# A change to a kernel

A Trainium2 kernel in raw Bass. Each change is traced through the code before it is run; then its result is given, and at the end why.

## The inputs

The reference program's inputs, by name, type and shape:

~~~text
x: float32 [6250, 256]
src: int32 [106250]
dst: int32 [106250]
L0_gnn_W: float32 [256, 256]
L0_gnn_att_src: float32 [8, 32]
L0_gnn_att_dst: float32 [8, 32]
L0_gnn_bias: float32 [256]
L0_gnn_gamma: float32 [256]
L0_gnn_beta: float32 [256]
L0_ffn_Wr: float32 [256, 8]
L0_ffn_br: float32 [8]
L0_ffn_ln_g: float32 [8, 256]
L0_ffn_ln_b: float32 [8, 256]
L0_ffn_W1: float32 [8, 256, 1024]
L0_ffn_b1: float32 [8, 1024]
L0_ffn_W2: float32 [8, 1024, 256]
L0_ffn_b2: float32 [8, 256]
~~~

## The kernel

This version passes the check below. Parts that the changes do not touch are left out, as marked.

~~~python
from contextlib import ExitStack
import numpy as np
import concourse.bass as bass
from concourse import mybir
ALU = mybir.AluOpType
ACT = mybir.ActivationFunctionType
AX = mybir.AxisListType
F32 = mybir.dt.float32
I32 = mybir.dt.int32
F16 = mybir.dt.float16
BF16 = mybir.dt.bfloat16
U8 = mybir.dt.uint8
P = 128
# ... lines 14 to 25 left out
def build_gnn_moe(nc, x, src, dst, W, att_src, att_dst, bias, gamma, beta,
                  Wr, br, ln_g, ln_b, W1, b1, W2, b2, out):
    N, D = x.shape
    HEADS, DH = att_src.shape
    E = src.shape[0]
    NE, _, HID = W1.shape
# ... lines 32 to 35 left out
    ET = ceil_div(E, P)
    SLOT_GROUPS = ceil_div(ET + NT, P)
    SLOTS_UP = SLOT_GROUPS * P
    EB = 8
    SLOTS = ceil_div(ET + NT - 1, EB) * EB
    BATCHES = SLOTS // EB
    USED = ET + NT - 1
    assert ET + 1 <= SLOTS_UP and SLOTS <= SLOTS_UP and SLOTS - ET <= NT and SLOTS - USED < EB
    ROW = D + HEADS
# ... lines 45 to 56 left out
    node_table = nc.dram_tensor("node_table", (N, ROW), F32, kind="Internal").ap()
# ... lines 58 to 64 left out
    with ExitStack() as ctx:
# ... lines 66 to 137 left out
        GB = 4
        early_b = early.at
        gather_ring = early.take("gather_ring", [P, GB, EB, ROW])
        OHB = 3
        onehot = early.take("onehot", [P, OHB, EB, P])
        onehotT = early.take("onehotT", [P, 2, EB * P], BF16)
        dst_row = early.take("dst_row", [P, 2, EB * P], U8)
        zbuf = early.take("zbuf", [P, 2, EB, HEADS])
        picked = early.take("picked", [P, 2, EB, PICK])
# ... lines 147 to 198 left out
        NG = 7
# ... lines 200 to 323 left out
        def sync_stage1(e):
# ... lines 325 to 334 left out
            def store(pair):
                n, k = pair[0], len(pair)
                r = rows_of(pair[-1])
                rows, table = acc[0:r, n, :], node_table[n * P:(n + k - 1) * P + r, :]
                if k == 2:
                    rows, table = acc[:, n:n + 2, :], table.rearrange("(k p) d -> p k d", p=P)
                e.wait_ge(rows_kept, 2 * pair[-1] + 1)
                e.dma_start(table, rows).then_inc(table_written, 16)
# ... lines 343 to 363 left out
        def scalar_loads(e):
            e.dma_start(w_ext[:, :, 0:D], W.rearrange("(k p) n -> p k n", p=P)).then_inc(w_loaded, 16)
            for i, a in enumerate((att_src, att_dst)):
                e.dma_start(att_rows[:, i, :], a.rearrange("h d -> (h d)").rearrange("(a n) -> a n", a=1)
                            .broadcast_to([P, D])).then_inc(w_loaded, 16)
# ... lines 369 to 372 left out
        def scalar_stage1(e):
            e.wait_ge(vector_const, EPS_MADE)
            for n in range(NT + 4):
# ... lines 376 to 392 left out
                g, which = divmod(n - LISTS_AT - 17, 2)
# ... lines 394 to 403 left out
        def pool_stage1(e):
            for n in range(NT + 4):
                i = n - LISTS_AT - 11
                if 0 <= i < SLOTS_KEPT:
                    g, which = divmod(i, 2)
# ... lines 409 to 421 left out
        def vector_slot_step(e, n):
# ... lines 423 to 450 left out
            if 0 <= i < SLOTS_KEPT:
                g, which = divmod(i, 2)
# ... lines 453 to 462 left out
            if 0 <= i < SLOTS_KEPT:
                g, which = divmod(i, 2)
# ... lines 465 to 475 left out
        def vector_stage1(e):
            def fold():
# ... lines 478 to 482 left out
                e.tensor_reduce(w_ext[:, :, D:D + PICK].rearrange("p k (i h) -> p k i h", i=2),
                                w_att[:, :, :, :].rearrange("p k i (h d) -> p k i h d", d=DH), AX.X, ALU.add
# ... lines 485 to 526 left out
            vector_order.of(e.tensor_tensor(own[:, :, :], a_dst_ap, max_all[:, 0:1, :].broadcast_to([P, NT, HEADS]),
# ... lines 528 to 536 left out
        def vector_starts_acc(e):
# ... lines 538 to 553 left out
            e.scalar_tensor_tensor(x_logit[:, :, :], sd_again[:, :].rearrange("p (n a) -> p n a", a=1).broadcast_to([P, NT, NE]),
# ... lines 555 to 559 left out
            for g in range(GROUPS):
                rows = acc[:, g * NG:(g + 1) * NG, 0:D].rearrange("p n (h d) -> p n h d", d=DH)
                e.tensor_tensor(rows, rows, own_weights[:, g * NG:(g + 1) * NG, :].rearrange("p n (h a) -> p n h a", a=1)
                                .broadcast_to([P, NG, HEADS, DH]), ALU.mult).then_inc(acc_started, 1)
# ... lines 564 to 630 left out
        def max_loads(e):
# ... lines 632 to 636 left out
            with e.Fori(0, ET) as i:
                e.wait_ge(m_sems["free"], i + 1)
                for to, of in ((m_col[:, 0:1], src_pad[bass.ds(i, 1), :].rearrange("a p -> p a")),
                               (m_col[:, 1:2], dst_pad[bass.ds(i, 1), :].rearrange("a p -> p a")),
                               (m_col[:, 2:3], flat[bass.ds(i * P + 1, P)].rearrange("(p a) -> p a", a=1)),
                               (m_row[0:HEADS, 0, :], dst_pad[bass.ds(i, 1), :].broadcast_to([HEADS, P])),
                               (m_row[0:HEADS, 1, :],
                                flat[bass.ds(i * P + 1, P)].rearrange("(a p) -> a p", a=1).broadcast_to([HEADS, P]))):
# ... lines 645 to 662 left out
        def max_turns(e):
            with e.Fori(0, ET) as i:
                e.wait_ge(m_sems["gathered"], (i + 1) * 16)
                e.sem_inc(m_sems["passed"], 1)
                e.transpose(bank[5][0:HEADS, 0:P], m_rows[:, D:ROW], ident[:, :]).then_inc(m_sems["turned"], 1)
                e.wait_ge(m_sems["scanned"], i + 1)
                e.sem_inc(m_sems["passed"], 1)
                e.transpose(bank[6][:, 0:HEADS], m_scan[0:HEADS, :], ident[0:HEADS, 0:HEADS]
                            ).then_inc(m_sems["back"], 1)
        def max_scans(e):
            e.memset(m_carry[0:HEADS, :], FAR_BELOW).then_inc(m_sems["order"], 1)
            e.memset(m_reset[0:HEADS, P:P + 1], 0.0).then_inc(m_sems["order"], 1)
            e.tensor_single_scalar(spare_row[:, :], part[:, :], float(NT * P), ALU.add).then_inc(m_sems["order"], 1)
            START, STEPS = 3, 12
            e.wait_ge(m_sems["order"], START)
            with e.Fori(0, ET) as i:
                done = [0]
                def step(made):
                    made.then_inc(m_sems["order"], 1)
                    done[0] += 1
                    e.wait_ge(m_sems["order"], i * STEPS + START + done[0])
                e.wait_ge(m_sems["loads"], (i + 1) * 16 * M_LOADS)
                step(e.tensor_copy(m_reset[0:HEADS, 0:1], m_reset[0:HEADS, P:P + 1]))
                step(e.tensor_copy(m_row_f[0:HEADS, :, :], m_row[0:HEADS, :, :]))
                step(e.tensor_tensor(m_reset[0:HEADS, 1:1 + P], m_row_f[0:HEADS, 0, :], m_row_f[0:HEADS, 1, :],
                                     ALU.not_equal))
                step(e.tensor_single_scalar(m_scan[0:HEADS, :], m_reset[0:HEADS, 0:P], FAR_BELOW, ALU.mult))
                step(e.tensor_copy(m_to_f[:, 0:2], m_col[:, 1:3]))
                step(e.tensor_tensor(m_to_f[:, 2:3], m_to_f[:, 0:1], m_to_f[:, 1:2], ALU.not_equal))
                step(e.scalar_tensor_tensor(m_to_f[:, 3:4], m_to_f[:, 0:1], spare_row[:, 0:1], m_to_f[:, 2:3],
                                            ALU.subtract, ALU.mult))
                step(e.tensor_tensor(m_to_f[:, 3:4], m_to_f[:, 3:4], spare_row[:, :], ALU.add))
                step(e.tensor_copy(m_to[:, 0:1], m_to_f[:, 3:4]))
                e.wait_ge(m_sems["turned"], i + 1)
                step(e.tensor_tensor_scan(m_scan[0:HEADS, :], m_scan[0:HEADS, :], bank[5][0:HEADS, 0:P],
                                          m_carry[0:HEADS, 0:1], ALU.add, ALU.max))
                step(e.tensor_copy(m_carry[0:HEADS, :], m_scan[0:HEADS, P - 1:P]))
                e.sem_inc(m_sems["scanned"], 1)
                e.wait_ge(m_sems["back"], i + 1)
                step(e.tensor_copy(m_out[:, :], bank[6][:, 0:HEADS]))
                e.sem_inc(m_sems["ready"], 1)
                assert done[0] == STEPS
            at = ET * STEPS + START
            e.wait_ge(m_sems["fetched"], 16)
            e.tensor_tensor(own2[:, :, :], m_table[:, :, :], acc[:, 0:NT, D:ROW], ALU.max).then_inc(m_sems["order"], 1)
            e.wait_ge(m_sems["order"], at + 1)
            e.tensor_tensor(own[:, :, :], a_dst_ap, own2[:, :, :], ALU.add).then_inc(m_sems["order"], 1)
            e.wait_ge(m_sems["order"], at + 2)
            e.scalar_tensor_tensor(shift_ap, own[:, :, :], NEG_SLOPE, own[:, :, :], ALU.mult, ALU.max
                                   ).then_inc(m_sems["order"], 1)
            e.wait_ge(m_sems["order"], at + 3)
        TOP_EXP = 14
        SW1, SH, SW2 = range(3)
        def power(e, out_, in_, scalar, op):
            e.wait_ge(vector_order.sem, vector_order.n)
            vector_order.of(e.tensor_single_scalar(out_, in_, scalar, op))
        def vector_powers(e, which, c, bound):
            ex_, sc_, un_ = (t[:, which, c] for t in (exponent, scale, unscale))
            power(e, ex_.bitcast(F32), bound, 1e-30, ALU.max)
            power(e, ex_, ex_, 23, ALU.arith_shift_right)
            e.wait_ge(vector_order.sem, vector_order.n)
            vector_order.of(e.tensor_scalar(sc_, ex_, -1, 254 + TOP_EXP, ALU.mult, ALU.add))
            power(e, un_, ex_, -TOP_EXP, ALU.add)
            power(e, sc_, sc_, 23, ALU.arith_shift_left)
            e.wait_ge(vector_order.sem, vector_order.n)
            return e.tensor_single_scalar(un_, un_, 23, ALU.arith_shift_left)
        def scale_of(which, ee):
            return scale[:, which, ee:ee + 1].bitcast(F32)
        gathered = [sem(f"gathered{b}") for b in range(GB)]
        onehot_made, onehotT_made, picks_done, scored, weighed, messages, summed, added = (
            sem(n) for n in ("onehot_made", "onehotT_made", "picks_done", "scored", "weighed", "messages", "summed", "added"))
# ... lines 734 to 740 stand in the diff
        tile_regs = {}
        w1_loaded, w2_loaded = sem("w1_loaded"), sem("w2_loaded")
        w1_bias_done, w1_max_made, w1_top_made, w1_scaled, w1_hi_made, w1_lo_made = (
            sem(n) for n in ("w1_bias_done", "w1_max_made", "w1_top_made", "w1_scaled", "w1_hi_made", "w1_lo_made"))
        w2_max_made, w2_top_made, w2_scaled, w2_hi_made, w2_lo_made = (
            sem(n) for n in ("w2_max_made", "w2_top_made", "w2_scaled", "w2_hi_made", "w2_lo_made"))
        w2_stored = [sem(f"w2_stored{i}") for i in range(2)]
        HALF = HID // 2
        PIECES = 2 * KD
        PIECE2 = KH * D // PIECES
        W1_AT, W2_AT, W_STEPS = GB, GB + 6, 12
        MEASURE_AT, TOP_AT, HI_AT = 2, 8, 8
        assert PIECES < W2_AT - W1_AT and PIECES < W_STEPS - (W2_AT - W1_AT)
        W_AT = EB * 3 * PICK
        B1_AT = W_AT + EB * HEADS
        assert W2_AT + NE * W_STEPS + 1 < BATCHES
        def w1_step(b):
            return divmod(b - W1_AT, W_STEPS) if b >= W1_AT else (-1, -1)
        def w2_step(b):
            return divmod(b - W2_AT, W_STEPS) if b >= W2_AT else (-1, -1)
        def w1_piece(i):
            k, h = divmod(i, 2)
            return k, slice(h * HALF, (h + 1) * HALF)
        def w2_piece(i):
            return slice(i * PIECE2, (i + 1) * PIECE2)
        def gain_of(k):
            return vecs[:, NE * KH:NE * (KH + KD)].rearrange("p (x c) -> p x c", c=KD)[:, :, k]
        def sync_w1(e, b):
            ee, step = w1_step(b)
            if step == 0 and ee < NE:
                if ee == 0:
                    e.wait_ge(acc_started, GROUPS)
                    e.wait_ge(edges_padded, EDGES_PADDED)
                    e.wait_ge(slots_kept, SLOTS_KEPT)
                    e.wait_ge(pick_split, 1)
                    e.wait_ge(blanks_written, BLANKS_WRITTEN)
                else:
                    e.wait_ge(w1_lo_made, PIECES * ee)
                    e.wait_ge(w1_hi_made, PIECES * ee)
                    e.wait_ge(w1_bias_done, ee)
                e.dma_start(w1_stage[:, :, :], W1[ee].rearrange("(k p) h -> p k h", p=P)).then_inc(w1_loaded, 16)
        def sync_w2(e, b):
            ee, step = w2_step(b)
            if step < 0:
                return
            i = step - HI_AT - 1
            if 0 <= i < PIECES - 1 and ee < NE:
                store_w2(e, ee, i)
            if step == 0:
                if ee:
                    store_w2(e, ee - 1, PIECES - 1)
                if ee < NE:
                    if ee:
                        e.wait_ge(w2_hi_made, PIECES * ee)
                        e.wait_ge(w2_lo_made, PIECES * ee)
                    e.dma_start(w2_stage[:, :].rearrange("p (c d) -> p c d", d=D),
                                W2[ee].rearrange("(c p) d -> p c d", p=P)).then_inc(w2_loaded, 16)
        def store_w2(e, ee, i):
            e.wait_ge(w2_hi_made, PIECES * ee + i + 1)
            e.wait_ge(w2_lo_made, PIECES * ee + i + 1)
            e.dma_start(w2_split[ee, :, :, w2_piece(i)], w2_out[:, i % 2, :, :]).then_inc(w2_stored[i % 2], 16)
        def wait_w2_stored(e, count):
            for i in range(2):
                if count[i]:
                    e.wait_ge(w2_stored[i], 16 * count[i])
        W2_STORED = (NE * PIECES // 2, NE * PIECES // 2)
        def pool_weights(e, b):
            ee, step = w1_step(b)
            if step == TOP_AT and ee < NE:
                e.wait_ge(w1_max_made, ee + 1)
# ... lines 811 to 913 left out
            h = step - MEASURE_AT
            if 0 <= h < 2:
                if h == 0:
                    e.wait_ge(w2_loaded, 16 * (ee + 1))
                vector_order.of(e.tensor_reduce(piece_max[:, KD + h:KD + h + 1],
                                                w2_stage[:, h * KH * D // 2:(h + 1) * KH * D // 2], AX.X, ALU.max,
                                                apply_absolute_value=True))
                if h == 1:
                    e.wait_ge(vector_order.sem, vector_order.n)
                    e.tensor_reduce(w2_max[:, ee:ee + 1], piece_max[:, KD:KD + 2], AX.X, ALU.max).then_inc(w2_max_made, 1)
            if step == TOP_AT:
                e.wait_ge(w2_top_made, ee + 1)
                vector_powers(e, SW2, slice(ee, ee + 1), w2_top[:, ee:ee + 1]).then_inc(w2_scaled, 1)
            if HI_AT < step < HI_AT + PIECES:
                vector_w2_lo(e, ee, step - HI_AT - 1)
        def tiles(g):
            return slice(g * NG, (g + 1) * NG)
        def slots_in(b):
            return range(b * EB, min((b + 1) * EB, USED))
        def final_at(g):
            return ET + (g + 1) * NG - 1
        def load_tiles(e, b):
            _, values = nc.values_load_multi_w_load_instructions(
                node_tile_row[0:1, b * EB:(b + 1) * EB], engines=[e.engine], min_val=0, max_val=NT,
                skip_runtime_bounds_check_because=IN_RANGE)
            tile_regs[e.engine, b] = values
        def pool_first_edges(e):
            e.wait_ge(slots_kept, SLOTS_KEPT)
            e.wait_ge(slot_keys_made, KEYS_MADE)
            e.wait_ge(rows_written, 16 * SLOT_GROUPS)
            e.wait_ge(table_written, TABLE_WRITTEN)
            pool_edges(e, range(GB))
        def pool_edges(e, batches):
            for b in batches:
                pool_weights(e, b)
                if b >= GB:
                    e.wait_ge(summed, (b - GB + 1) * EB)
                for j, s in enumerate(slots_in(b)):
                    e.indirect_dma_start(
                        out=gather_ring[:, b % GB, j, :], out_offset=None, in_=node_table,
                        in_offset=bass.IndirectOffsetOnAxis(ap=src_slot[:, s:s + 1], axis=0)
                    ).then_inc(gathered[b % GB], 16)
        def pick_bank(b):
            return bank[PICKS[b % 2]][:, 0:W_AT].rearrange("p (j i c) -> p j c i", i=3, c=PICK)
        def weights(b):
            return bank[PICKS[b % 2]][:, W_AT:W_AT + EB * HEADS].rearrange("p (j h) -> p j h", h=HEADS)
        def vector_edges(e):
            def add(b, j):
                s = b * EB + j
                e.wait_ge(summed, s + 1)
                if s:
                    e.wait_ge(added, s)
                a = acc[:, bass.ds(tile_regs[e.engine, b][j], 1), :]
                e.tensor_tensor(a, a, bank[AGG[s % len(AGG)]][:, 0:ROW].rearrange("p (a c) -> p a c", a=1), ALU.add
                                ).then_inc(added, 1)
            def sum_picks(b):
                e.wait_ge(picks_done, b + 1)
                vector_order.of(e.tensor_reduce(picked[:, b % 2, :, :], pick_bank(b), AX.X, ALU.add))
                vector_w1_bias(e, b)
            def score(b):
                e.wait_ge(gathered[b % GB], 16 * (EB * (b // GB) + len(slots_in(b))))
                e.wait_ge(vector_order.sem, vector_order.n)
                if b:
                    e.wait_ge(weighed, 2 * b)
                vector_order.of(e.tensor_tensor(zbuf[:, 0, :, :], gather_ring[:, b % GB, :, D:ROW],
                                                picked[:, b % 2, :, 0:HEADS], ALU.add))
                e.wait_ge(vector_order.sem, vector_order.n)
                vector_order.of(e.scalar_tensor_tensor(zbuf[:, 1, :, :], zbuf[:, 0, :, :], NEG_SLOPE,
                                                       zbuf[:, 0, :, :], ALU.mult, ALU.max))
                e.wait_ge(vector_order.sem, vector_order.n)
                vector_order.of(e.tensor_tensor(zbuf[:, 0, :, :], zbuf[:, 1, :, :], picked[:, b % 2, :, HEADS:PICK],
# ... lines 985 to 999 stand in the diff
                e.wait_ge(vector_order.sem, vector_order.n)
                rows = acc[:, tiles(g), 0:D].rearrange("p n (h d) -> p n h d", d=DH)
                e.tensor_tensor(rows, rows, acc[:, tiles(g), D:ROW].rearrange("p n (h a) -> p n h a", a=1)
                                .broadcast_to([P, NG, HEADS, DH]), ALU.mult).then_inc(normalised, 1)
            def divide_final(done):
                while divided[0] < GROUPS and final_at(divided[0]) <= done:
# ... lines 1006 to 1032 stand in the diff
            def picks(b):
# ... lines 1034 to 1040 stand in the diff
                                    onehotT[:, b % 2, j * P:(j + 1) * P],
                                    pick_parts[:, bass.ds(tile_regs[e.engine, b][j], 1), :, :]
                                    .rearrange("p a i c -> p (a i c)"), start=True, stop=True)
                made.then_inc(picks_done, 1)
            e.wait_ge(rows_kept, 2 * NT)
            e.wait_ge(slot_keys_made, KEYS_MADE)
            e.wait_ge(vector_const, PICK_ZERO)
            e.wait_ge(pick_split, 1)
# ... lines 1049 to 1067 stand in the diff
                e.wait_ge(scalar_order.sem, scalar_order.n)
                e.activation(of, of, ACT.Relu, bias=ones[:, 0:1], scale=-2.0).then_inc(sem_, 1)
            def make_onehotT(b):
                e.wait_ge(dst_row_loaded[b % 2], 16 * (b // 2 + 1))
                if b >= 2:
                    e.wait_ge(picks_done, b - 1)
                one_where_zero(onehotT[:, b % 2, :], e.activation(onehotT[:, b % 2, :], dst_row[:, b % 2, :], ACT.Abs,
                                                                  bias=minus_one_up[:, :]), onehotT_made)
            def make_onehot(b):
                if b >= OHB:
                    e.wait_ge(summed, (b - OHB + 1) * EB)
                for j in range(EB):
                    s = b * EB + j
                    made = e.activation(onehot[:, b % OHB, j, :], iota_free[:, :], ACT.Abs, bias=neg_dst[:, s:s + 1])
                one_where_zero(onehot[:, b % OHB, :, :], made, onehot_made)
            e.wait_ge(vector_const, MINUS_ONE_UP)
            make_onehotT(0)
            make_onehotT(1)
            e.wait_ge(slots_kept, SLOTS_KEPT)
            make_onehot(0)
            for b in range(BATCHES):
                if b == 1:
                    e.wait_ge(x_logit_made, 1)
                    e.dma_start(x_logits, x_logit[:, :, :].rearrange("p n e -> p (n e)")).then_inc(x_logit_stored, 16)
                if b == 4:
# ... lines 1093 to 1099 stand in the diff
                    make_onehotT(b + 2)
                scalar_w1(e, b)
                scalar_w2(e, b)
                if b + 1 < BATCHES:
                    make_onehot(b + 1)
        def sync_edges(e):
            def load_row(b):
                if b >= 2:
                    e.wait_ge(onehotT_made, b - 1)
                e.dma_start(dst_row[:, b % 2, :],
                            dst_rows[b * EB:(b + 1) * EB, :].rearrange("(a j) p -> a (j p)", a=1).broadcast_to([P, EB * P])
                            ).then_inc(dst_row_loaded[b % 2], 16)
            e.wait_ge(rows_written, 16 * SLOT_GROUPS)
            for b in range(3):
                load_row(b)
            for b in range(BATCHES + 2):
                sync_w1(e, b)
                sync_w2(e, b)
                if b + 3 < BATCHES:
                    load_row(b + 3)
        stage3_rows = sem("stage3_rows")
        STAGE3_ROWS = 16 * 5
        chunk_turned, chunk_kept, chunk_measured = (sem(n) for n in ("chunk_turned", "chunk_kept", "chunk_measured"))
        var_known, shift_unit_made, shift_spread, shift_split, scale_unit_made = (
            sem(n) for n in ("var_known", "shift_unit_made", "shift_spread", "shift_split", "scale_unit_made"))
        sd_made, below_made, iotas_made = (sem(n) for n in ("sd_made", "below_made", "iotas_made"))
        IOTAS = 19
        x_again = [sem(f"x_again{i}") for i in range(RB)]
        resid_made = sem("resid_made")
        X_AGAIN = [16 * (1 if rows_of((g + 1) * NG - 1) == P else 3) for g in range(GROUPS)]
        x1_stored = [sem(f"x1_stored{i}") for i in range(3)]
        STORED = [16 * (1 if rows_of((g + 1) * NG - 1) == P else 2) for g in range(GROUPS)]
        ROWS_STORED = sum(STORED[1:])
        def wait_x_again(e, g):
            e.wait_ge(x_again[g % RB], sum(X_AGAIN[g % RB:g + 1:RB]))
        def wait_stored(e, g):
            e.wait_ge(x1_stored[g % 3], sum(STORED[g % 3:g + 1:3]))
        x1_scaled, x1_made, logits_kept = sem("x1_scaled"), sem("x1_made"), sem("logits_kept")
        var_made, sd1_made, var2_made, sd2_made, gains_made = (
            sem(n) for n in ("var_made", "sd1_made", "var2_made", "sd2_made", "gains_made"))
        rows_made = sem("rows_made")
        rows_stored = [sem(f"x_rows_stored{i}") for i in range(2)]
        logits_shifted, exps_made, chosen_made, ranked, totals_done = (
            sem(n) for n in ("logits_shifted", "exps_made", "chosen_made", "ranked", "totals_done"))
        meta_made, meta_stored = sem("meta_made"), sem("meta_stored")
        hots_made, hots_used, idx_made, experts_known = (
            sem(n) for n in ("hots_made", "hots_used", "idx_made", "experts_known"))
        w2_ready, b2_loaded = sem("w2_ready"), sem("b2_loaded")
        RANK, TOT, LIST = 5, 6, 7
        TURNS = (PICKS, (0, 1), (3, 4))
        TURN_RING, X1_RING, SPREAD = len(TURNS), 6, 6
        RESID_AHEAD, LATE_AT = 24, 16
        HALVES = (slice(0, 4 * NG), slice(4 * NG, NT))
        def wait_edges(e):
            e.wait_ge(added, USED)
            e.wait_ge(summed, USED)
            e.wait_ge(weighed, 2 * BATCHES)
            e.wait_ge(w1_lo_made, PIECES * NE)
            e.wait_ge(w2_lo_made, PIECES * NE)
            wait_w2_stored(e, W2_STORED)
        def wait_x1(e, g):
            e.wait_ge(x1_made, (g + 1) * NG)
        def across(ap, n):
            return ap.bitcast(F32).rearrange("p (x a) -> p x a", a=1).broadcast_to([P, NE, n])
        def chain(e, made):
            vector_order.of(made)
            e.wait_ge(vector_order.sem, vector_order.n)
        def vector_columns(e):
            e.wait_ge(vector_order.sem, vector_order.n)
            chain(e, e.scalar_tensor_tensor(h_bound[:, :], w1_top[:, :, 0], float(D), w1_top[:, :, 1], ALU.mult, ALU.add))
            vector_order.of(vector_powers(e, SH, slice(0, NE), h_bound[:, :]))
# ... lines 1171 to 1175 left out
            vector_order.of(e.tensor_copy(expert_cols[:, :, HS_COL:HS_COL + 1], across(scale[:, SH, :], 1)))
            vector_order.of(e.tensor_tensor(expert_cols[:, :, Y_COL:Y_COL + 1], across(unscale[:, SH, :], 1),
                                            across(unscale[:, SW2, :], 1), ALU.mult))
        def scalar_stage3_loads(e):
            wait_edges(e)
            for to, of in ((bias_col, bias), (gamma_col, gamma), (beta_col, beta)):
                e.dma_start(to, of.rearrange("(k p) -> p k", p=P), allow_slow_non_contiguous=True).then_inc(stage3_rows, 16)
            e.wait_ge(x_logit_stored, 16)
            e.dma_start(prob[:, :, :].rearrange("p n e -> p (n e)"), x_logits).then_inc(stage3_rows, 16)
            e.dma_start(br_row[:, :], br.rearrange("(a n) -> a n", a=1).broadcast_to([P, NE])).then_inc(stage3_rows, 16)
        def scalar_resid(e, n):
            g = n // NG
            if n % NG == 0:
                wait_x_again(e, g)
            e.activation(r_ring[:, g % RB, n % NG, :], r_ring[:, g % RB, n % NG, :], ACT.Identity,
                         bias=x_shift[:, n:n + 1], scale=rstd[:, n:n + 1]).then_inc(resid_made, 1)
        def tiles_in(c):
            return range(c * CHUNK, min((c + 1) * CHUNK, NT))
        def chunk_bank(c, k):
            return bank[TURNS[c % TURN_RING][k]]
        def vector_norm(e):
            wait_edges(e)
            def measure(c):
                e.wait_ge(chunk_turned, c + 1)
                nodes = sum(rows_of(n) for n in tiles_in(c))
                for k in range(KD):
                    e.bn_stats(feat[:, k, c, :], chunk_bank(c, k)[:, 0:nodes]).then_inc(chunk_measured, 1)
            for c in range(CHUNKS):
                measure(c)
            e.wait_ge(chunk_measured, KD * CHUNKS)
            for k in range(KD):
                vector_order.of(e.bn_aggr(agg[:, 0, k, :], feat[:, k, 0:WHOLE, :].rearrange("p c i -> p (c i)")))
                vector_order.of(e.bn_aggr(agg[:, 1, k, :], feat[:, k, WHOLE, :]))
            e.wait_ge(vector_order.sem, vector_order.n)
            few = LAST / N
            mean0, var0, mean1, var1 = (agg[:, i, :, j] for i in range(2) for j in range(2))
            chain(e, e.tensor_tensor(gap_col, mean0, mean1, ALU.subtract))
            vector_order.of(e.scalar_tensor_tensor(gap2_col, gap_col, few * (1.0 - few), gap_col, ALU.mult, ALU.mult))
            chain(e, e.scalar_tensor_tensor(mean_col, gap_col, -few, mean0, ALU.mult, ALU.add))
            chain(e, e.scalar_tensor_tensor(var_col, var0, 1.0 - few, gap2_col, ALU.mult, ALU.add))
            e.scalar_tensor_tensor(var_col, var1, few, var_col, ALU.mult, ALU.add).then_inc(var_known, 1)
            e.wait_ge(stage3_rows, STAGE3_ROWS)
            chain(e, e.tensor_tensor(back_col, mean_col, bias_col, ALU.add))
            chain(e, e.tensor_tensor(back_col, bias_col, back_col, ALU.subtract))
            chain(e, e.memset(part_rows[:, :], 0.0))
            for at in (0, 32, 64):
                vector_order.of(e.memset(part_rows[at:at + 1, :], 1.0))
            e.wait_ge(iotas_made, IOTAS)
            e.tensor_single_scalar(valid[:, :], tok[:, :], float(N), ALU.is_lt)
            chain(e, e.tensor_scalar(below[:, :], iota_free[:, :], part[:, 0:1], None, ALU.is_gt))
            e.tensor_tensor(tok16[:, :], tok_in_block[:, 0:NT], valid[:, :], ALU.mult).then_inc(below_made, 1)
            e.wait_ge(sd_made, 1)
            chain(e, e.reciprocal(scale_col, sd_col))
            chain(e, e.tensor_tensor(scale_col, scale_col, gamma_col, ALU.mult))
            chain(e, e.tensor_tensor(shift_col, back_col, scale_col, ALU.mult))
            chain(e, e.tensor_tensor(shift_col, shift_col, beta_col, ALU.add))
            for k in range(KD):
                e.tensor_scalar(shifted_unit[:, k, :], unit[:, k, :], shift_col[:, k:k + 1], None, ALU.mult
                                ).then_inc(shift_unit_made, 1)
            for k in range(KD):
                e.tensor_scalar(scaled_unit[:, k, :], unit[:, k, :], scale_col[:, k:k + 1], None, ALU.mult
                                ).then_inc(scale_unit_made, 1)
            e.wait_ge(shift_spread, 1)
            spread = bank[SPREAD][:, 0:ACROSS]
            chain(e, e.tensor_copy(shift_parts[:, :], spread))
            chain(e, e.tensor_tensor(shift_rest[:, :], spread, shift_parts[:, :], ALU.subtract))
            e.tensor_copy(shift_parts[32:64, :], shift_rest[32:64, :]).then_inc(shift_split, 1)
            chain(e, e.tensor_copy(shift_parts[64:P, :], shift_rest[64:P, :]))
            e.tensor_tensor(shift_parts[64:P, :], shift_rest[64:P, :], shift_parts[64:P, :], ALU.subtract
                            ).then_inc(shift_split, 1)
        def tensor_norm(e):
# ... lines 1247 to 1253 stand in the diff
                    e.wait_ge(chunk_kept, KD * (c - TURN_RING + 1))
                for k in range(KD):
                    for n in tiles_in(c):
                        made = e.transpose(chunk_bank(c, k)[:, n % CHUNK * P:(n % CHUNK + 1) * P], acc[:, n, k * P:(k + 1) * P],
                                           ident[:, :])
                made.then_inc(chunk_turned, 1)
            e.wait_ge(shift_unit_made, KD)
            e.matmul(bank[SPREAD][:, 0:ACROSS], ones[:, :], shifted_unit[:, 0, :], start=True, stop=False)
            e.matmul(bank[SPREAD][:, 0:ACROSS], ones[:, :], shifted_unit[:, 1, :], start=False, stop=True
                     ).then_inc(shift_spread, 1)
        def scalar_norm(e):
            def keep(c):
                at = tiles_in(c)
                for k in range(KD):
                    e.wait_ge(chunk_measured, KD * c + k + 1)
                    e.activation(acc[:, at[0]:at[-1] + 1, k * P:(k + 1) * P],
                                 chunk_bank(c, k)[:, 0:len(at) * P].rearrange("p (n m) -> p n m", m=P), ACT.Copy
                                 ).then_inc(chunk_kept, 1)
            e.activation(sd_col, ones[:, 0:KD], ACT.Sqrt)
            for c in range(CHUNKS):
                keep(c)
            e.wait_ge(var_known, 1)
            e.activation(sd_col, var_col, ACT.Sqrt, bias=eps[:, :]).then_inc(sd_made, 1)
            for n in range(RESID_AHEAD):
                scalar_resid(e, n)
        def pool_iotas(e):
            wait_edges(e)
            def iota(ap, pattern, base, step):
                e.iota(ap, pattern, base=base, channel_multiplier=step, allow_small_or_imprecise_dtypes=True
                       ).then_inc(iotas_made, 1)
            iota(iota_e[:, :, :], [[0, NT], [1, NE]], -NE, 0)
            iota(tok[:, :], [[P, NT]], 0, 1)
            iota(tok_in_block[:, :], [[0, BLOCKS], [P, 2 * NG]], 1, 1)
            iota(list_off[:, :, :], [[2 * NG * P, BLOCKS], [0, FT]], 0, 0)
            iota(blank_at[:, :], [[0, 1]], N + 1, 1)
            iota(slot_tile[:, 0:PAIRS_F], [[2, PAIRS_F]], 0, 0)
            iota(slot_tile[:, PAIRS_F:FS], [[1, SINGLES]], 2 * PAIRS_F, 0)
            iota(slot_odd[:, 0:PAIRS_F], [[1, PAIRS_F]], 0, 0)
            iota(slot_odd[:, PAIRS_F:FS], [[1, SINGLES]], 2 * PAIRS_F, 0)
            iota(iota_lane[:, :, :], [[1, P], [0, NG]], 0, 0)
            iota(iota_tile[:, :, :], [[1, FT], [0, NG]], 0, 0)
            e.memset(unit[:, :, :], 0.0).then_inc(iotas_made, 1)
            e.memset(same[:, :, :], 1.0).then_inc(iotas_made, 1)
            e.memset(meta[:, :, :], 0.0).then_inc(iotas_made, 1)
            e.wait_ge(iotas_made, 14)
            for k in range(KD):
                e.tensor_copy(unit[:, k, k * (P + NE):k * (P + NE) + P], ident[:, :]).then_inc(iotas_made, 1)
                e.tensor_copy(unit[:, k, P:P + NE], wrc[:, k, :]).then_inc(iotas_made, 1)
            e.memset(same[:, :, 0:1], 0.0).then_inc(iotas_made, 1)
        def x1_bank(n):
            return bank[n % X1_RING]
        def by_half(ap):
            return ap.rearrange("p (k m) -> p k m", m=P)
        def vector_x1(e):
            def x1(n):
                g = n // NG
                e.wait_ge(resid_made, n + 1)
                e.wait_ge(x1_scaled, n + 1)
                both = x1_bank(n)[:, 0:KD * (P + NE)].rearrange("p (k m) -> p k m", m=P + NE)[:, :, 0:P]
                e.tensor_tensor(by_half(acc[:, n, 0:D]), both, by_half(r_ring[:, g % RB, n % NG, :]), ALU.add
                                ).then_inc(x1_made, 1)
            def stats(n):
                e.wait_ge(x1_made, n + 1)
                vector_order.of(e.bn_stats(bn6[:, n, :], acc[:, n, 0:D]))
            def tt(o, a, b, op):
                return vector_order.of(e.tensor_tensor(o, a, b, op))
            def join():
                e.wait_ge(vector_order.sem, vector_order.n)
            def variances(h):
                t = HALVES[h]
                m0, v0, m1, v1 = (bn6[:, t, i] for i in (1, 2, 4, 5))
# ... lines 1325 to 1366 left out
            vector_order.of(e.tensor_tensor(pr, pr, rs1[:, :].rearrange("p (n a) -> p n a", a=1).broadcast_to([P, NT, NE]),
                                            ALU.mult))
            gains(1)
        def vector_route(e):
            def per_tile(ap):
                return ap.rearrange("p (n a) -> p n a", a=1).broadcast_to([P, NT, NE])
            def per_expert(ap):
                return ap.rearrange("p (a h) -> p a h", a=1).broadcast_to([P, NT, NE])
# ... lines 1375 to 1384 left out
            for c, best in enumerate((w0, w1)):
# ... lines 1386 to 1449 left out
            def for_hot(of, n):
                return of.rearrange("p (a n) -> p a n", a=1).broadcast_to([P, n, NG])
            e.wait_ge(rows_stored[0], 16)
            for i in range(TOP * GROUPS):
                g, c = divmod(i, TOP)
# ... lines 1455 to 1475 left out
            def slots_of(cum):
                return cum.rearrange("p (a h) -> p a h", a=1).broadcast_to([P, FS, NE])
            def along(ap):
                return ap.rearrange("p (s a) -> p s a", a=1).broadcast_to([P, FS, NE])
# ... lines 1480 to 1491 left out
        def tensor_stage3(e):
# ... lines 1493 to 1509 left out
            for i in range(TOP * GROUPS):
                b, at = divmod(i, 2 * TOP)
# ... lines 1512 to 1517 left out
        def scalar_stage3(e):
# ... lines 1519 to 1532 left out
            def rows(g):
# ... lines 1534 to 1546 left out
            for g in range(2):
                rows(g)
            e.wait_ge(logits_shifted, 1)
            e.activation(top[:, 0, :], top[:, 0, :], ACT.Exp).then_inc(exps_made, 1)
            for g in range(2, GROUPS):
                rows(g)
# ... lines 1553 to 1557 left out
            e.dma_start(b2_all[:, :, :].rearrange("p e d -> p (e d)"),
                        b2.rearrange("e d -> (e d)").rearrange("(a n) -> a n", a=1).broadcast_to([P, NE * D])
# ... lines 1560 to 1620 left out
        def load_experts(e, s):
            hi = min(s + EL, FS)
            _, values = nc.values_load_multi_w_load_instructions(
# ... lines 1624 to 1705 left out
        def tensor_ffn(e):
# ... lines 1707 to 1717 left out
            def hidden(s):
# ... lines 1719 to 1723 left out
                for h in range(2):
# ... lines 1725 to 1727 left out
                    for c in range(KH // 2):
                        to = bank[HB[2 * h + c // 2]][:, c % 2 * PW:c % 2 * PW + w]
                        at = (h * KH // 2 + c) * P
                        for k in range(KD):
                            for n, (m, x_) in enumerate(((w1_hi, k), (w1_hi, KD + k), (w1_lo, k))):
# ... lines 1733 to 1735 left out
            def output(s):
# ... lines 1737 to 1742 left out
                for i in range(width(s)):
                    ts = slice(i * P, (i + 1) * P)
                    for c in range(KH):
                        if i == 0 and c % (KH // 2) == 0:
                            e.wait_ge(hidden_split, 2 * s + 2 * c // KH + 1)
                        for n, (a, b) in enumerate(((hid_hi, 0), (hid_hi, 1), (hid_lo, 0))):
# ... lines 1749 to 1818 left out
        def _(e):
# ... lines 1820 to 1825 left out
        def _(e):
# ... lines 1827 to 1830 left out
            pool_edges(e, range(GB, BATCHES))
# ... lines 1832 to 1834 left out
        def _(e):
# ... lines 1836 to 1843 left out
        def _(e):
# ... lines 1845 to 1853 left out
        def _(e):
# ... lines 1855 to 1879 left out
~~~

## The check

Each version is built for the chip and then run in the instruction-level simulator with its race detector on. The run must end, and the outputs must be finite and agree with the reference within bounds. A version can fail by a data race, a semaphore race, a deadlock, NaN or inf, wrong values, a read of memory that it has not written, or a refusal by the build. The simulator fills memory that was never written with NaN and refuses most reads of bytes that still belong to an earlier tile.

## Change 1, to the kernel above

~~~diff
--- before.py
+++ after.py
@@ -734,7 +734,7 @@
         normalised = sem("normalised")
         dst_row_loaded = [sem(f"dst_row_loaded{i}") for i in range(2)]
         scalar_order = Order(sem("scalar_order"))
-        AGG = (0, 1, 3, 4)
+        AGG, ADDS_BEHIND = (0, 1, 3, 4), 3
         PICKS = (2, 7)
         idle_bank, IDLE_PRODUCTS = bank[5], 16
         gained = bank[6]
@@ -985,15 +985,17 @@
                                                 ALU.max))
                 e.wait_ge(vector_order.sem, vector_order.n)
                 e.tensor_tensor(zbuf[:, 1, :, :], zbuf[:, 1, :, :], zbuf[:, 0, :, :], ALU.subtract).then_inc(scored, 1)
-            def message(b):
-                rows = gather_ring[:, b % GB, :, 0:D].rearrange("p j (h d) -> p j h d", d=DH)
-                e.wait_ge(weighed, 2 * b + 1)
-                e.tensor_tensor(rows, rows, weights(b).rearrange("p j (h a) -> p j h a", a=1)
-                                .broadcast_to([P, EB, HEADS, DH]), ALU.mult).then_inc(messages, 1)
-            def adds(b):
-                load_tiles(e, b)
-                for j in range(len(slots_in(b))):
-                    add(b, j)
+            def message(b, j):
+                row = gather_ring[:, b % GB, j, 0:D].rearrange("p (h d) -> p h d", d=DH)
+                if j == 0:
+                    e.wait_ge(weighed, 2 * b + 1)
+                e.tensor_tensor(row, row, weights(b)[:, j, :].rearrange("p (h a) -> p h a", a=1)
+                                .broadcast_to([P, HEADS, DH]), ALU.mult).then_inc(messages, 1)
+            def messages_and_adds(b):
+                for j, s in enumerate(slots_in(b)):
+                    message(b, j)
+                    if s >= ADDS_BEHIND:
+                        add(*divmod(s - ADDS_BEHIND, EB))
             def divide(g):
                 e.wait_ge(added, final_at(g))
                 vector_order.of(e.reciprocal(acc[:, tiles(g), D:ROW], acc[:, tiles(g), D:ROW]))
@@ -1006,27 +1008,23 @@
                     divide(divided[0])
                     divided[0] += 1
             divided = [0]
-            LAST_B = BATCHES - 1
             e.wait_ge(acc_started, GROUPS)
             sum_picks(0)
-            for b in range(LAST_B):
+            for b in range(BATCHES):
+                load_tiles(e, b)
                 score(b)
                 vector_w1(e, b)
                 vector_w2(e, b)
-                sum_picks(b + 1)
-                message(b)
-                if b:
-                    divide_final((b - 1) * EB)
-                    adds(b - 1)
-            adds(LAST_B - 1)
-            score(LAST_B)
-            message(LAST_B)
-            divide_final(LAST_B * EB)
-            adds(LAST_B)
+                if b + 1 < BATCHES:
+                    sum_picks(b + 1)
+                messages_and_adds(b)
+                divide_final(slots_in(b)[-1] + 1 - ADDS_BEHIND)
+            for s in range(USED - ADDS_BEHIND, USED):
+                add(*divmod(s, EB))
             divide_final(USED)
-        def keep_clock(e):
+        def keep_clock(e, products):
             halves = ones[:, :].bitcast(BF16)
-            for _ in range(IDLE_PRODUCTS):
+            for _ in range(products):
                 e.matmul(idle_bank[:, :].rearrange("p (k n) -> p k n", k=2), halves[:, 0:P],
                          halves.rearrange("p (a n) -> p a n", a=1).broadcast_to([P, 2, 2 * P]), start=True, stop=True)
         def tensor_edges(e):
@@ -1034,7 +1032,7 @@
                 load_tiles(e, b)
                 e.wait_ge(onehotT_made, b + 1)
                 if b >= 2:
-                    e.wait_ge(messages, b - 1)
+                    e.wait_ge(messages, (b - 1) * EB)
                 tensor_w1_bias(e, b)
                 for j in range(EB):
                     made = e.matmul(bank[PICKS[b % 2]][:, j * 3 * PICK:(j + 1) * 3 * PICK],
@@ -1049,19 +1047,20 @@
             picks(0)
             picks(1)
             for b in range(BATCHES):
-                if b + 2 < BATCHES:
-                    picks(b + 2)
                 if b == 0:
                     e.wait_ge(acc_started, GROUPS)
-                keep_clock(e)
+                keep_clock(e, IDLE_PRODUCTS // 2)
                 e.wait_ge(onehot_made, b + 1)
                 e.wait_ge(weighed, 2 * b + 2)
-                e.wait_ge(messages, b + 1)
                 for j, s in enumerate(slots_in(b)):
+                    keep_clock(e, IDLE_PRODUCTS // 2 // EB)
+                    e.wait_ge(messages, s + 1)
                     if s >= len(AGG):
                         e.wait_ge(added, s - len(AGG) + 1)
                     e.matmul(bank[AGG[s % len(AGG)]][:, 0:ROW], onehot[:, b % OHB, j, :], gather_ring[:, b % GB, j, :],
                              start=True, stop=True).then_inc(summed, 1)
+                if b + 2 < BATCHES:
+                    picks(b + 2)
         def scalar_edges(e):
             def one_where_zero(of, made, sem_):
                 scalar_order.of(made)
@@ -1093,7 +1092,7 @@
                     e.wait_ge(x_logit_stored, 16)
                 e.wait_ge(scored, b + 1)
                 if b >= 2:
-                    e.wait_ge(messages, b - 1)
+                    e.wait_ge(messages, (b - 1) * EB)
                 e.activation(weights(b), zbuf[:, 1, :, :], ACT.Exp).then_inc(weighed, 1)
                 e.activation(gather_ring[:, b % GB, :, D:ROW], zbuf[:, 1, :, :], ACT.Exp).then_inc(weighed, 1)
                 if b + 2 < BATCHES:
@@ -1247,7 +1246,7 @@
             for c in range(CHUNKS):
                 e.wait_ge(normalised, tiles_in(c)[-1] // NG + 1)
                 if c == 0:
-                    e.wait_ge(messages, BATCHES)
+                    e.wait_ge(messages, USED)
                 if c == 1:
                     e.wait_ge(added, USED)
                 if c >= TURN_RING:
~~~

### Trace

1. Hunks in order.
   - Constants: `ADDS_BEHIND = 3` joins `AGG`.
   - Vector: `message(b, j)` works on one row of `gather_ring` and increments `messages` per slot. `messages_and_adds` interleaves the adds three slots behind. The main loop runs all batches, `load_tiles` moves ahead of `score`, and a tail of three adds follows.
   - `keep_clock` takes a count and still writes bank 5.
   - Tensor: `picks` waits on `messages` at `(b - 1) * EB`, products wait per slot, and `picks(b + 2)` moves behind the products.
   - Scalar: its `messages` wait is rescaled.
   - `tensor_norm` waits for `messages` at `USED`.

2. Counts of `messages`. The old unit was one per batch; the new one is one per slot of `slots_in(b)`, so the total is `USED`.
   - `picks(b)` overwrites bank `PICKS[b % 2]`, whose weights were last read by batch b-2. Batches 0 to b-2 give (b-1)*8 increments, which equals the wait.
   - The scalar write of `weights(b)` needs the same count. Only the final batch may be short, and neither rescaled wait counts it, since b-2 is at most BATCHES-3.
   - `e.wait_ge(messages, USED)` is the exact total. All printed waits match. Left-out block bodies could hold another, but none is printed.

3. Operands of the new `message`. `row` is [P, HEADS, DH] inside SBUF. `weights(b)[:, j, :]` is [P, HEADS] in PSUM, broadcast over DH. That is one PSUM input to a Vector instruction, within the limit the Trainium skill's PSUM page gives. The output is SBUF fp32 and exactly overlays its input. The wait `weighed >= 2*b + 1` at j = 0 covers the later j, since one exp writes all eight rows of weights. The second exp writes columns D:ROW, disjoint from 0:D.

4. Can a product read a row too early? Slot s waits for `messages` at s+1 and `weighed` at 2b+2, so both column ranges of its row are ready. For slot 0 that is messages 1 and weighed 2. The one-hot is covered by `onehot_made >= b + 1`. Later messages write other j rows while the product reads row j, so no bytes are shared.

5. `AGG` banks 0, 1, 3, 4. Product s writes bank `AGG[s % 4]` after `added >= s - 3`, meaning add s-4 is complete. Add s reads after `summed >= s + 1`. At s = 4, product 4 waits for added 1, and add 0 runs after message 3, which does not depend on product 4. Every reuse of a bank is separated by a completion count.

6. Trip within a batch, s = 12 (b = 1, j = 4). Vector performs message 12, then add 9, which waits for summed 10. Product 9 needs messages 10 (issued) and added 6 (adds 0 to 5, issued by message 8). Nothing later on Vector is needed.

7. Does moving `picks(b + 2)` close a cycle with `sum_picks(b + 1)`? At Vector batch b, `sum_picks(b + 1)` needs `picks_done` b+2. Tensor issues `picks(b + 1)` after the products of batch b-1.
   - The last such product is s = 8b-1, needing messages 8b and added 8b-4.
   - By the end of batch b-1 Vector has issued messages 8b and adds 0 to 8b-4, a count of 8b-3. That exceeds the need.
   - `picks(b + 1)` itself waits for messages 8b, also reached, and `onehotT_made` b+2, which scalar batch b-1 makes after `picks_done` b.
   - First trip: `picks(1)` is issued before the loop, and `picks(2)` after products 0 to 7, which need messages 8 and added 4; Vector has issued adds 0 to 4, a count of 5. The order is acyclic.

8. The adds now wait within the same batch, so product b must not depend on Vector past `sum_picks(b + 1)`. It needs `onehot_made` b+1, made in scalar batch b-1 after `scalar_w1(b - 1)` and `scalar_w2(b - 1)`. Their bodies are left out. Vector issues `vector_w1(b)`, `vector_w2(b)` and `sum_picks(b + 1)` before `message(b, 0)`, as it did before its old message. The old `score(b + 1)` waited for `weighed` 2b+2, which also lies behind those scalar calls, so they could not legally need Vector work later than batch b. What they could need from batch b is ahead of the new adds, apart from messages and adds themselves. Scalar's own one-hot wait in batch b-1, `summed >= (b - 2) * 8`, concerns old batches.

9. The gather ring: Pool waits for summed (b-3)*8 before gather b. `score(b)` therefore needs the products of batch b-4 only, long issued by then.

10. Pick-bank collisions. While Vector sums bank (b+1)%2, scalar may write weights in bank b%2. `picks(b + 2)` into bank b%2 waits for all messages of batch b. Scalar writes `weights(b + 1)` only after `scored` b+2, issued after `sum_picks(b + 1)`. The per-slot reads of `weights(b)` stay inside these bounds.

11. `load_tiles(b)` on Vector is earlier. Who wrote `node_tile_row` first? `sum_picks(0)` waits for `picks_done` 1, and Tensor reaches `picks(0)` behind `slot_keys_made`, loading the same row there. For j below 3 the adds use batch b-1's entries: at s = 8, `divmod(5, 8)` gives (0, 5), kept in `tile_regs`. So up to eleven old and new values are live together instead of eight. The Trainium skill does not say how many registers an engine has; this rests on the allocator.

12. `vector_w1` and `vector_w2` now also run at BATCHES-1. The assert gives BATCHES-2 >= `W2_AT + NE * W_STEPS`, so the old loop already ran a batch with ee = NE for W2, and with ee >= NE for W1. Their ee guards fall in left-out lines. The printed `if step == TOP_AT:` has no guard of its own, so an unseen one matters; no printed line shows a failure.

13. Adds and divides. The loop adds s = 0 to USED-4, and the tail adds USED-3 to USED-1, so `added` reaches USED. With a short last batch, `divmod` picks either of the last two batches, both loaded. `divide_final(slots_in(b)[-1] + 1 - ADDS_BEHIND)` passes the exact number of adds issued, so `divide` waits only for completed-or-issued adds. Later adds belong to later tiles by the unchanged `final_at`.

14. `keep_clock`: 16//2 = 8 before the slots and 16//2//8 = 1 per slot, 16 per full batch. It stays in bank 5 after the `acc_started` wait, and no printed edge code reads that bank. After the loop, `tensor_norm` uses pick banks only after messages USED, and banks 0 and 1 after added USED.

15. Weighing: no certain fault appears. The riskiest new access is the `picks(b + 2)` write into the bank from which single-row messages read weights; `e.wait_ge(messages, (b - 1) * EB)` closes it. Residual risk lies in registers and the left-out weight helpers. The forecast is that the version should pass.

Verdict before the run: it passes the check (chance of passing: 84 in 100).

### Result

The version passed the check. It also gave the right result on a Trainium2 chip.

## Why change 1 passed

A near version deadlocked:

~~~text
DeadlockException: Deadlock detected!
simulate(): machine quiescent with 7 timeline(s) still parked — deadlock:
  Core 0: PE waits for DVE, DVE waits for PE.
  The program has branches, so an instruction said to be still to come may never run.
  Core 0: PE is stuck at I-58820 (FusedRegOps, just before kernel.py:1038): messages (Sem167) is 4 and must be >= 8. DVE I-9714 (TensorTensor, kernel.py:992) would add 1, but comes 2 instructions after I-57812, where DVE is stuck; 874 more instructions would add to it.
[cut]
~~~

From that version to this one:

~~~diff
--- before.py
+++ after.py
@@ -1048,6 +1048,4 @@
             picks(1)
             for b in range(BATCHES):
-                if b + 2 < BATCHES:
-                    picks(b + 2)
                 if b == 0:
                     e.wait_ge(acc_started, GROUPS)
@@ -1062,4 +1060,6 @@
                     e.matmul(bank[AGG[s % len(AGG)]][:, 0:ROW], onehot[:, b % OHB, j, :], gather_ring[:, b % GB, j, :],
                              start=True, stop=True).then_inc(summed, 1)
+                if b + 2 < BATCHES:
+                    picks(b + 2)
         def scalar_edges(e):
             def one_where_zero(of, made, sem_):
~~~

The easiest break was the place of `picks(b + 2)` on the Tensor queue. `picks(b)` waits `e.wait_ge(messages, (b - 1) * EB)`, so `picks(2)` needs 8 messages, all of batch 0. Messages and adds are now interleaved: with `ADDS_BEHIND` at 3, `add(0, 0)` follows message 3 and waits for `summed` at 1.

In the near version `picks(b + 2)` opened the loop body, ahead of batch 0's products. Vector had made messages 0 to 3, then likely parked at that first add; no product had been issued. The message matches: "messages (Sem167) is 4 and must be >= 8", with the next `messages` increment 2 instructions past the one where DVE is stuck. It does not name DVE's wait on `summed`.

In this version `picks(b + 2)` stands after the products. Product 0 needs only message 1, so add 0 can run. Product 7 needs messages 8 and added 4, while Vector issues adds 0 to 4 by message 7. `picks(2)` then finds 8 messages made. The replaced code made all messages of a batch in one instruction before its adds, so the early call was safe there.

The rule comes from the code and the message: a queue's wait must not need work that depends on later instructions of that queue.

The trace in hindsight. The forecast was right. Step 7 decided it: it asked whether the moved call closes a cycle and counted messages 8 and added 4 against adds 0 to 4. It did not say that the old place would hang, and step 15 ranked the bank overwrite as the riskiest access instead. The result settles the doubt of step 11 about up to eleven live register values (eight new, three old), and for this run the left-out bodies behind steps 8 and 12, on which those steps rested. The chip's right result is a separate run.

To carry over. When a batch-wide message is split per slot and interleaved with adds that wait for products, check that the product queue does not wait for the whole batch's messages before issuing that batch's first product.
